# A change to a kernel

A Trainium2 kernel in raw Bass. Each change is traced through the code before it is run; then its result is given, and at the end why.

## The inputs

The reference program's inputs, by name, type and shape:

~~~text
x: float32 [8, 256, 512]
ctx_2048: float32 [8, 256, 512]
L0_xattn_time_decay: float32 [512]
L0_xattn_time_first: float32 [512]
L0_ffn_gate_w: float32 [8, 512]
L0_ffn_w1: float32 [8, 512, 2048]
L0_ffn_b1: float32 [8, 2048]
L0_ffn_w2: float32 [8, 2048, 512]
L0_ffn_b2: float32 [8, 512]
~~~

## The kernel

This version passes the check below. Parts that the changes do not touch are left out, as marked.

~~~python
from contextlib import ExitStack
import concourse.bass as bass
from concourse import mybir
P = 128
F32 = mybir.dt.float32
F16 = mybir.dt.float16
BF16 = mybir.dt.bfloat16
I32 = mybir.dt.int32
U32 = mybir.dt.uint32
ALU = mybir.AluOpType
ACT = mybir.ActivationFunctionType
AX_X = mybir.AxisListType.X
AX_XY = mybir.AxisListType.XY
LN_EPS = 1e-5
LAG_STATES = 1
LAG_INVERSE = 2
LAG_RATIO = 3
LAG_TURN_Y = 6
LAG_RESIDUAL = 7
# ... lines 20 to 25 stand in the diff
        eng.wait_ge(sem, value)
def wkv_moe_kernel(nc, x, ctx_in, time_decay, time_first, gate_w, w1, b1, w2, b2, out):
    B, T, C = x.shape
    E, _, DFF = w1.shape
    TOPK = 2
    N = B * T
    TILES = N // P
    CT = C // P
    GB = 4
    GT = GB * P
    NG = TILES // GB
    RB = GT // T
    SEG = T + 1
    FC = 512
    FT = FC // P
# ... lines 41 to 46 stand in the diff
    out_v = out.rearrange("b t c -> (b t) c").rearrange("(n p) c -> p n c", p=P)
    with ExitStack() as ctx:
        def sb(name, shape, dt):
            return ctx.enter_context(nc.sbuf_tensor(name, shape, dt))
        def sem(name):
            return ctx.enter_context(nc.semaphore(name))
        xa = sb("xa", [P, TILES, C], F32)
        xh = sb("xh", [P, CT, N], F16)
        xl = sb("xl", [P, CT, N], F16)
        stage1 = sb("stage1", [P, CT, FC], F32)
        stage2 = sb("stage2", [P, FT, C], F32)
        ident = sb("ident", [P, P], F32)
        ones = sb("ones", [P, P], F32)
        rows = sb("rows", [P, P], F32)
        b1rows = sb("b1rows", [P, P], F32)
        gate_rows = sb("gate_rows", [E, C], F32)
# ... lines 63 to 70 stand in the diff
        b1T = sb("b1T", [P, E, DFF // P], F32)
        gT = sb("gT", [P, CT, E], F32)
# ... lines 73 to 84 left out
        logits = sb("logits", [P, TILES, E], F32)
        tot = sb("tot", [P, E], F32)
        top = sb("top", [P, 8], F32)
        topi = sb("topi", [P, 8], U32)
        topf = sb("topf", [P, 8], F32)
        iota = sb("iota", [P, E], F32)
        pick = sb("pick", [P, TOPK, E], F32)
        lsel = sb("lsel", [P, TOPK, TILES], F32)
        lmax = sb("lmax", [P, TILES], F32)
        lexp = sb("lexp", [P, TOPK, TILES], F32)
# ... lines 95 to 113 stand in the diff
        TP = CT * RB * SEG
# ... lines 115 to 129 stand in the diff
        WS = CT * FC
        w1h = yb[:, 0:2 * WS].rearrange("p (a k f) -> p a k f", a=2, k=CT)
        w1l = yb[:, 2 * WS:4 * WS].rearrange("p (a k f) -> p a k f", a=2, k=CT)
        w2h = yb[:, 4 * WS:6 * WS].rearrange("p (a k f) -> p a k f", a=2, k=FT)
        w2l = yb[:, 6 * WS:8 * WS].rearrange("p (a k f) -> p a k f", a=2, k=FT)
        vb = arena_v[:, :].bitcast(F16)
        HS = NB * FT * GT
        hh = vb[:, 0:HS].rearrange("p (n k t) -> p n k t", n=NB, k=FT)
        hl = vb[:, HS:2 * HS].rearrange("p (n k t) -> p n k t", n=NB, k=FT)
        g32 = arena_t[:, 0:FT * GT].rearrange("p (k t) -> p k t", k=FT)
        b2b = arena_t[:, TU:TU + TOPK * C].rearrange("p (k c) -> p k c", k=TOPK)
        bt = arena_t[:, TU + TOPK * C:TU + 2 * TOPK * C].rearrange("p (k c) -> p k c", k=TOPK)
        ps = ctx.enter_context(nc.psum_tensor("ps", [P, 8, 512], F32))
        psK = [ps[:, 0, :], ps[:, 1, :]]
        psV = [ps[:, 2, :], ps[:, 3, :]]
        psY = ps[:, 4, :]
        psX = [ps[:, 5, :], ps[:, 6, :]]
# ... lines 147 to 158 stand in the diff
        d_out = sem("d_out")
        c_pool = sem("c_pool")
        c_id = sem("c_id")
        c_cols = sem("c_cols")
        c_rowsT = sem("c_rowsT")
# ... lines 164 to 169 stand in the diff
        bn_done = sem("bn_done")
        mv_ready = sem("mv_ready")
        lnv_done = sem("lnv_done")
        rstd_ready = sem("rstd_ready")
        nmr_ready = sem("nmr_ready")
# ... lines 175 to 183 stand in the diff
        num_done = sem("num_done")
        den_done = sem("den_done")
        lnd_done = sem("lnd_done")
        r_ready = sem("r_ready")
        y_done = sem("y_done")
# ... lines 189 to 201 left out
        rt = sem("rt")
        top_ready = sem("top_ready")
        l_ready = sem("l_ready")
        lexp_ready = sem("lexp_ready")
        rw_ready = sem("rw_ready")
        rwd_ready = sem("rwd_ready")
# ... lines 208 to 214 stand in the diff
        w2h_ready = sem("w2h_ready")
        w2l_ready = sem("w2l_ready")
        up_mm = sem("up_mm")
        g_ready = sem("g_ready")
        hh_ready = sem("hh_ready")
        hl_ready = sem("hl_ready")
        down_mm = sem("down_mm")
# ... lines 222 to 224 left out
        block = ctx.enter_context(nc.Block())
        STEPS = TILES + LAG_LOGIT
# ... lines 227 to 233 stand in the diff
                    if more:
                        early(c + par + 1, 1 - par)
                    up(c + par, par, 1)
                    down(c + par, par, 0)
                    if more:
                        prepare(c + par + 1, 1 - par)
                    if eng is pe_engine:
                        with eng.Fori(1, NB - 1) as n:
                            up(c + par, par, n + 1)
                            down(c + par, par, n)
                    else:
                        for n in range(1, NB - 1):
                            up(c + par, par, n + 1)
                            down(c + par, par, n)
# ... lines 248 to 256 stand in the diff
        @block.sync
        def _(sp):
            for t in range(GB):
                sp.dma_start(xa[:, t, :], x_v[:, t, :]).then_inc(d_x0[t], 16)
            for g in range(NG):
                if g >= 1:
# ... lines 263 to 281 stand in the diff
                load_chunk(0, j, j)
            with sp.Fori(0, CPE) as j:
                load_chunk(1, j, j + CPE)
            with sp.Fori(0, TILES) as t:
                sp.wait_ge(acc_done, t + NCH * TILES + 1)
# ... lines 287 to 289 left out
        def _(pool):
# ... lines 291 to 294 left out
            nc.gpsimd.memset(ones[:, :], 1.0).then_inc(c_pool, 1)
# ... lines 296 to 298 left out
            nc.gpsimd.memset(mask[:, :].rearrange("p (b n) -> p b n", n=SEG)[:, :, 0:2], 0.0).then_inc(c_pool, 1)
# ... lines 300 to 322 stand in the diff
                nc.gpsimd.tensor_scalar(x2n[:, t % 2, :], xa[:, t, :], nm[:, t:t + 1], rs2[:, t:t + 1],
                                        ALU.add, ALU.mult).then_inc(x2n_ready, 1)
            for s in range(STEPS):
                if at(s, LAG_RATIO) is not None:
                    ratio(at(s, LAG_RATIO))
# ... lines 328 to 334 stand in the diff
                for k in range(TOPK):
                    nc.gpsimd.tensor_tensor(bt[:, k, :], b2b[:, k, :], rw[:, k, bass.ds(t, 1)].broadcast_to([P, C]),
                                            ALU.mult).then_inc(b2_step, 1)
                pool.wait_ge(b2_step, t * 3 + 2)
                nc.gpsimd.tensor_tensor(bt[:, 0, :], bt[:, 0, :], bt[:, 1, :], ALU.add).then_inc(b2_step, 1)
# ... lines 340 to 344 left out
        def _(act):
# ... lines 346 to 358 left out
            def first_norm(t):
                g, j = divmod(t, GB)
                act.wait_ge(nmr_ready, g + 1)
                nc.scalar.activation(kn[:, g, j, :], xa[:, t, :], ACT.Identity,
                                     scale=rstd[:, t:t + 1], bias=nmr[:, t:t + 1]).then_inc(kn_ready, 1)
            def keys(u):
# ... lines 365 to 374 stand in the diff
                    wait(act, sq_done, t)
                    nc.scalar.activation(junk, xa[:, t, :], ACT.Square,
                                         bias=nm[:, t:t + 1], accum_out=ssq[:, t:t + 1]).then_inc(sq_done, 1)
                if u is not None:
                    den = ek[:, u % CT, :]
# ... lines 380 to 392 left out
            def high(t):
                act.wait_ge(x2T_ready, t + 1)
                nc.scalar.activation(xh[:, :, t * P:(t + 1) * P], psX[t % 2].rearrange("p (k n) -> p k n", k=CT),
                                     ACT.Copy, scale=X_SCALE).then_inc(xh_ready, 1)
# ... lines 397 to 399 left out
            act.wait_ge(c_cols, 1)
# ... lines 401 to 407 stand in the diff
                if at(s, LAG_SPLIT) is not None:
                    high(at(s, LAG_SPLIT))
                variance_and_inverse(at(s, LAG_RESIDUAL), at(s, LAG_INVERSE))
                g, j = s // GB + 1, s % GB
                if g < NG:
                    if j == 0:
                        first_rstd(g)
                    if j == 1 or j == 2:
                        first_norm(g * GB + 2 * (j - 1))
                        first_norm(g * GB + 2 * (j - 1) + 1)
            act.wait_ge(l_ready, 1)
            nc.scalar.activation(lexp[:, :, :], lsel[:, :, :], ACT.Exp, scale=1.0 / X_SCALE).then_inc(lexp_ready, 1)
            nc.scalar.preload_act_table(ACT.Gelu_apprx_tanh)
# ... lines 421 to 446 stand in the diff
                j = t % GB
                wait(dve, mv_ready, t - GB + 1)
# ... lines 449 to 452 left out
            def minus_mean(g):
                dve.wait_ge(rstd_ready, g + 1)
                nc.vector.scalar_tensor_tensor(nmr[:, g * GB:(g + 1) * GB], mv[:, g * GB:(g + 1) * GB, 0], -1.0,
# ... lines 456 to 474 stand in the diff
                                               accum_out=sm[:, t:t + 1]).then_inc(x1_ready, 1)
                dve.wait_ge(x1_ready, t + 1)
                nc.vector.tensor_scalar(nm[:, t:t + 1], sm[:, t:t + 1], -1.0 / C, None, ALU.mult).then_inc(nm_ready, 1)
# ... lines 478 to 491 left out
            dve.wait_ge(c_rowsT, 1)
# ... lines 493 to 505 stand in the diff
                nc.vector.tensor_copy(b1T[:, :, :].rearrange("p e f -> p (e f)"), psM[:, 128:256]).then_inc(c_ready, 1)
# ... lines 507 to 540 left out
            def link(ins):
                step[0] += 1
                ins.then_inc(rt, 1)
                dve.wait_ge(rt, step[0])
# ... lines 545 to 547 left out
            link(nc.vector.max(top[:, :], tot[:, :]))
            nc.vector.max_index(topi[:, :], top[:, :], tot[:, :]).then_inc(top_ready, 1)
# ... lines 550 to 635 stand in the diff
                    dve.wait_ge(down_mm, (c + 1) * TILES + tile + 1)
                    dve.wait_ge(b2_done, tile + 1)
                    dve.wait_ge(acc_done, c * TILES + tile + 1)
                    xt = xa[:, bass.ds(tile, 1), :].rearrange("p a c -> p (a c)")
# ... lines 640 to 648 stand in the diff
            pe.wait_ge(d_rows, 32)
# ... lines 650 to 657 left out
            def turn_k(u):
# ... lines 659 to 662 left out
                for t in range(GB):
                    last = nc.tensor.transpose(psK[j % 2][:, t * P:(t + 1) * P], kn[:, g, t, j * P:(j + 1) * P],
                                               ident[:, :])
                last.then_inc(kT_ready, 1)
            def turn_v(u):
# ... lines 668 to 674 stand in the diff
                last.then_inc(vT_ready, 1)
# ... lines 676 to 715 left out
            pe.wait_ge(lg_done, TILES)
            nc.tensor.matmul(psM[:, 128:128 + TILES * E], ones[:, :], logits[:, :, :].rearrange("p t e -> p (t e)"),
                             start=True, stop=True).then_inc(tot_mm, 1)
# ... lines 719 to 741 stand in the diff
                pe.wait_ge(hl_ready, c * (NB * FT) + n * FT + FT)
                for t in range(GB):
                    pe.wait_ge(acc_done, (c + 1) * TILES + n * GB + t - 1)
                    for f in range(FT):
                        hid_h = hh[:, bass.ds(n, 1), f, t * P:(t + 1) * P].rearrange("p a t -> p (a t)")
                        hid_l = hl[:, bass.ds(n, 1), f, t * P:(t + 1) * P].rearrange("p a t -> p (a t)")
                        nc.tensor.matmul(psB[t % 2], hid_h, w2h[:, par, f, :], start=(f == 0), stop=False)
                        nc.tensor.matmul(psB[t % 2], hid_h, w2l[:, par, f, :], start=False, stop=False)
# ... lines 750 to 756 stand in the diff
def kernel(**inputs):
# ... lines 758 to 763 left out
    for name in _INS:
        a = _np.ascontiguousarray(inputs[name])
        arrays[f"in_{name}_dram"] = a
        args.append(nc.dram_tensor(f"in_{name}_dram", a.shape, _mybir.dt.from_np(a.dtype), kind="ExternalInput").ap())
    for i, (shape, dtype) in enumerate(_OUTS):
        dt = _mybir.dt.from_np(_np.dtype(dtype))
        args.append(nc.dram_tensor(f"out_{i}_dram", shape, dt, kind="ExternalOutput").ap())
# ... lines 771 to 773 left out
~~~

## The check

Each version is built for the chip and then run in the instruction-level simulator with its race detector on. The run must end, and the outputs must be finite and agree with the reference within bounds. A version can fail by a data race, a semaphore race, a deadlock, NaN or inf, wrong values, a read of memory that it has not written, or a refusal by the build. The simulator fills memory that was never written with NaN and refuses most reads of bytes that still belong to an earlier tile.

## Change 1, to the kernel above

~~~diff
--- before.py
+++ after.py
@@ -20,6 +20,7 @@
 LAG_NORM = 8
 LAG_SPLIT = 9
 LAG_LOGIT = 10
+U_MAX = 80.0
 X_SCALE = 1024.0
 def wait(eng, sem, value):
     if not (isinstance(value, int) and value <= 0):
@@ -41,6 +42,7 @@
     CPE = DFF // FC
     NCH = TOPK * CPE
     NB = N // GT
+    HID, W2, NS = FT, FT + 1, FT + 2
     assert NB == 4 and FT == 4 and CT == 4 and GB == 4 and C == 512 and NCH % 2 == 0
     x_v = x.rearrange("b t c -> (b t) c").rearrange("(n p) c -> p n c", p=P)
     v_v = ctx_in.rearrange("b t c -> (b t) c").rearrange("(n p) c -> p n c", p=P)
@@ -63,8 +65,10 @@
         cols = sb("cols", [P, 2 * CT], F32)
         edec = sb("edec", [P, CT], F32)
         dcol = sb("dcol", [P, CT], F32)
-        um = sb("um", [P, CT], F32)
-        nup = sb("nup", [P, CT], F32)
+        bonus = sb("bonus", [P, CT], F32)
+        half = sb("half", [P, CT], F32)
+        minus_half = sb("minus_half", [P, CT], F32)
+        ebonus = sb("ebonus", [P, CT], F32)
         mask = sb("mask", [P, RB * SEG], F32)
         decay = sb("decay", [P, CT, RB * SEG], F32)
         eps = sb("eps", [P, 1], F32)
@@ -95,19 +99,18 @@
         lsum = sb("lsum", [P, TILES], F32)
         linv = sb("linv", [P, TILES], F32)
         rw = sb("rw", [P, TOPK, TILES], F32)
-        ptmp = sb("ptmp", [P, TILES, E], F32)
-        b1tmp = sb("b1tmp", [P, DFF // P, E], F32)
+        ptmp = sb("ptmp", [P, TOPK, TILES, E], F32)
+        b1tmp = sb("b1tmp", [P, TOPK, DFF // P, E], F32)
         b1c = sb("b1c", [P, TOPK, DFF // P], F32)
         mb = sb("mb", [P, TOPK], F32)
         mb2 = sb("mb2", [P, NCH], F32)
-        mx = sb("mx", [P, NCH, 2], F32)
-        q = sb("q", [P, NCH, 3], F32)
-        eb = sb("eb", [P, 2, 3], I32)
-        eh = sb("eh", [P, 2, 3], I32)
-        ei = sb("ei", [P, 2, 3], I32)
-        scale = sb("scale", [P, 2, 3], F32)
-        descale = sb("descale", [P, 2, 3], F32)
-        gsc = sb("gsc", [P, 2], F32)
+        mx = sb("mx", [P, NCH, NS], F32)
+        q = sb("q", [P, NCH, NS], F32)
+        mq = sb("mq", [P, NCH], F32)
+        eb = sb("eb", [P, 2, NS], I32)
+        scale = sb("scale", [P, 2, NS], F32)
+        descale = sb("descale", [P, 2, NS], F32)
+        gsc = sb("gsc", [P, 2, FT], F32)
         bias = sb("bias", [P, 2, FT], F32)
         rwc = sb("rwc", [P, NCH, TILES], F32)
         rwd = sb("rwd", [P, 2, TILES], F32)
@@ -115,15 +118,13 @@
         TU = CT * GT
         arena_y = sb("arena_y", [P, NG * TU], F32)
         arena_v = sb("arena_v", [P, NG * TU], F32)
-        arena_t = sb("arena_t", [P, 2 * TU + 2 * TP], F32)
+        arena_t = sb("arena_t", [P, TU + 3 * TP], F32)
         arena_s = sb("arena_s", [P, 3 * C], F32)
         kn = arena_y[:, :].rearrange("p (g t c) -> p g t c", g=NG, t=GB)
         yT = arena_y[:, :].rearrange("p (g k n) -> p g k n", g=NG, k=CT)
         vn = arena_v[:, :].rearrange("p (n c) -> p n c", c=C)
         ek = arena_t[:, 0:TU].rearrange("p (k n) -> p k n", k=CT)
-        ekv = arena_t[:, TU:2 * TU].rearrange("p (k n) -> p k n", k=CT)
-        s1 = arena_t[:, 2 * TU:2 * TU + TP].rearrange("p (k n) -> p k n", k=CT)
-        sv = arena_t[:, 2 * TU + TP:2 * TU + 2 * TP].rearrange("p (k n) -> p k n", k=CT)
+        s1, eav, sv = [arena_t[:, TU + i * TP:TU + (i + 1) * TP].rearrange("p (k n) -> p k n", k=CT) for i in range(3)]
         x2n = arena_s[:, 0:2 * C].rearrange("p (a c) -> p a c", a=2)
         junk = arena_s[:, 2 * C:3 * C]
         yb = arena_y[:, :].bitcast(F16)
@@ -147,12 +148,13 @@
         psM = ps[:, 7, :]
         psA = [ps[:, n, :] for n in range(FT)]
         psB = [ps[:, 4, :], ps[:, 5, :]]
-        psS = ps[:, 6, 0:3]
+        psS = ps[:, 6, 0:NS]
         d_x0 = [sem(f"d_x0_{t}") for t in range(GB)]
         d_x = [sem(f"d_x{g}") for g in range(1, NG)]
         d_v = [sem(f"d_v{g}") for g in range(NG)]
         d_rows = sem("d_rows")
         d_gate = sem("d_gate")
+        d_w1f = [sem(f"d_w1f{f}") for f in range(FT)]
         d_w1 = sem("d_w1")
         d_w2 = sem("d_w2")
         d_b2 = sem("d_b2")
@@ -164,6 +166,7 @@
         c_edec = sem("c_edec")
         c_dcol = sem("c_dcol")
         c_dve = sem("c_dve")
+        c_bonus = sem("c_bonus")
         c_gateT = sem("c_gateT")
         c_g3 = sem("c_g3")
         c_ready = sem("c_ready")
@@ -175,9 +178,8 @@
         kn_ready = sem("kn_ready")
         kT_ready = sem("kT_ready")
         vT_ready = sem("vT_ready")
-        ek_ready = sem("ek_ready")
+        k1_ready = sem("k1_ready")
         keys_ready = sem("keys_ready")
-        sv_in = sem("sv_in")
         v_used = sem("v_used")
         sv_ready = sem("sv_ready")
         s1_ready = sem("s1_ready")
@@ -208,7 +210,10 @@
         mx_done = sem("mx_done")
         q_ready = sem("q_ready")
         sum_ready = sem("sum_ready")
-        sc_step = sem("sc_step")
+        eb_ready = sem("eb_ready")
+        de_ready = sem("de_ready")
+        gsc_ready = sem("gsc_ready")
+        bias_ready = sem("bias_ready")
         sc_ready = sem("sc_ready")
         w1h_ready = sem("w1h_ready")
         w1l_ready = sem("w1l_ready")
@@ -227,7 +232,7 @@
         def at(s, lag):
             return s - lag if 0 <= s - lag < TILES else None
         pe_engine = nc.tensor
-        def walk_chunks(eng, up, down, early, prepare):
+        def walk_chunks(eng, up, down, early, prepare, start):
             def pair(c, last):
                 for par in range(2):
                     more = not (last and par == 1)
@@ -248,9 +253,7 @@
                     if more:
                         up(c + par + 1, 1 - par, 0)
                     down(c + par, par, NB - 1)
-            early(0, 0)
-            prepare(0, 0)
-            up(0, 0, 0)
+            start()
             with eng.Fori(0, NCH // 2 - 1) as i:
                 pair(2 * i, False)
             pair(NCH - 2, True)
@@ -263,19 +266,24 @@
                     sp.dma_start(xa[:, g * GB:(g + 1) * GB, :], x_v[:, g * GB:(g + 1) * GB, :]).then_inc(d_x[g - 1], 16)
                 sp.dma_start(vn[:, g * GB:(g + 1) * GB, :], v_v[:, g * GB:(g + 1) * GB, :]).then_inc(d_v[g], 16)
             sp.wait_ge(top_ready, 1)
-            picked = [sp.value_load(topi[0:1, k:k + 1], min_val=0, max_val=E - 1) for k in range(TOPK)]
+            picked = [sp.value_load(topi[0:1, 0:1], min_val=0, max_val=E - 1)]
+            def w1_part(k, j):
+                return w1[bass.ds(picked[k], 1), :, bass.ds(j * FC, FC)].rearrange("e (k p) f -> p (e k) f", p=P)
+            def w2_part(k, j):
+                return w2[bass.ds(picked[k], 1), bass.ds(j * FC, FC), :].rearrange("e (k p) d -> p (e k) d", p=P)
             def load_chunk(k, j, c):
-                wait(sp, w1h_ready, c)
-                wait(sp, w1l_ready, c)
-                sp.dma_start(stage1[:, :, :],
-                             w1[bass.ds(picked[k], 1), :, bass.ds(j * FC, FC)]
-                             .rearrange("e (k p) f -> p (e k) f", p=P)).then_inc(d_w1, 16)
-                wait(sp, w2h_ready, c)
-                wait(sp, w2l_ready, c)
-                sp.dma_start(stage2[:, :, :],
-                             w2[bass.ds(picked[k], 1), bass.ds(j * FC, FC), :]
-                             .rearrange("e (k p) d -> p (e k) d", p=P)).then_inc(d_w2, 16)
-            load_chunk(0, 0, 0)
+                sp.wait_ge(w1h_ready, c * FT)
+                sp.wait_ge(w1l_ready, c * FT)
+                sp.dma_start(stage1[:, :, :], w1_part(k, j)).then_inc(d_w1, 16)
+                sp.wait_ge(w2h_ready, c)
+                sp.wait_ge(w2l_ready, c)
+                sp.dma_start(stage2[:, :, :], w2_part(k, j)).then_inc(d_w2, 16)
+            for f in range(FT):
+                sp.dma_start(stage1[:, :, f * P:(f + 1) * P],
+                             w1[bass.ds(picked[0], 1), :, f * P:(f + 1) * P]
+                             .rearrange("e (k p) f -> p (e k) f", p=P)).then_inc(d_w1f[f], 16)
+            sp.dma_start(stage2[:, :, :], w2_part(0, 0)).then_inc(d_w2, 16)
+            picked.append(sp.value_load(topi[0:1, 1:2], min_val=0, max_val=E - 1))
             for k in range(TOPK):
                 sp.dma_start(b2b[:, k, :], b2[bass.ds(picked[k], 1), :].broadcast_to([P, C])).then_inc(d_b2, 16)
             with sp.Fori(1, CPE) as j:
@@ -300,23 +308,23 @@
             nc.gpsimd.memset(s1.rearrange("p k (b n) -> p (k b) n", n=SEG)[:, :, 0:1], 1.0).then_inc(c_pool, 1)
             for e in range(E):
                 nc.gpsimd.memset(iota[:, e:e + 1], float(e)).then_inc(c_pool, 1)
-            def shifted(buf, j):
-                return buf[:, j, :].rearrange("p (b n) -> p b n", n=SEG)[:, :, 0:T]
-            def sums(u):
+            def rows_of(buf, j):
+                return buf[:, j, :].rearrange("p (b n) -> p b n", n=T)
+            def padded(buf, j):
+                return buf[:, j, :].rearrange("p (b n) -> p b n", n=SEG)
+            def denominator(u):
                 j = u % CT
-                pool.wait_ge(sv_ready, u + 1)
-                num = ekv[:, j, :].rearrange("p (b n) -> p b n", n=T)
-                nc.gpsimd.tensor_tensor(num, num, shifted(sv, j), ALU.add).then_inc(num_done, 1)
+                pool.wait_ge(keys_ready, u + 1)
                 pool.wait_ge(s1_ready, u + 1)
-                den = ek[:, j, :].rearrange("p (b n) -> p b n", n=T)
-                nc.gpsimd.tensor_tensor(den, den, shifted(s1, j), ALU.add).then_inc(den_done, 1)
+                nc.gpsimd.tensor_tensor(rows_of(ek, j), rows_of(ek, j), padded(s1, j)[:, :, 0:T],
+                                        ALU.add).then_inc(den_done, 1)
             def ratio(u):
                 g, j = divmod(u, CT)
                 pool.wait_ge(r_ready, u + 1)
                 pool.wait_ge(num_done, u + 1)
                 if j == 0:
                     pool.wait_ge(kT_ready, g * CT + CT)
-                nc.gpsimd.tensor_tensor(yT[:, g, j, :], ekv[:, j, :], ek[:, j, :], ALU.mult).then_inc(y_done, 1)
+                nc.gpsimd.tensor_tensor(rows_of(yT[:, g], j), padded(eav, j)[:, :, 1:SEG], rows_of(ek, j), ALU.mult).then_inc(y_done, 1)
             def second_norm(t):
                 pool.wait_ge(rs2_ready, t + 1)
                 wait(pool, x2T_ready, t - 1)
@@ -328,7 +336,7 @@
                 if at(s, LAG_NORM) is not None:
                     second_norm(at(s, LAG_NORM))
                 if at(s, LAG_STATES) is not None:
-                    sums(at(s, LAG_STATES))
+                    denominator(at(s, LAG_STATES))
             pool.wait_ge(rw_ready, 1)
             pool.wait_ge(d_b2, 16 * TOPK)
             with pool.Fori(0, TILES) as t:
@@ -365,10 +373,10 @@
                 j = u % CT
                 act.wait_ge(kT_ready, u + 1)
                 wait(act, y_done, u - CT + 1)
-                nc.scalar.activation(ek[:, j, :], psK[j % 2], ACT.Exp, bias=um[:, j:j + 1]).then_inc(ek_ready, 1)
                 nc.scalar.activation(s1[:, j, :].rearrange("p (b n) -> p b n", n=SEG)[:, :, 1:SEG],
                                      psK[j % 2].rearrange("p (b n) -> p b n", n=T), ACT.Exp,
-                                     bias=nup[:, j:j + 1]).then_inc(keys_ready, 1)
+                                     bias=minus_half[:, j:j + 1]).then_inc(k1_ready, 1)
+                nc.scalar.activation(ek[:, j, :], psK[j % 2], ACT.Exp, bias=half[:, j:j + 1]).then_inc(keys_ready, 1)
             def variance_and_inverse(t, u):
                 if t is not None:
                     act.wait_ge(nm_ready, t + 1)
@@ -401,7 +409,8 @@
             nc.scalar.activation(edec[:, :], cols[:, 0:CT], ACT.Exp).then_inc(c_edec, 1)
             act.wait_ge(c_edec, 1)
             nc.scalar.activation(dcol[:, :], edec[:, :], ACT.Exp, scale=-1.0).then_inc(c_dcol, 1)
-            act.wait_ge(c_dve, 2)
+            act.wait_ge(c_bonus, 3)
+            nc.scalar.activation(ebonus[:, :], bonus[:, :], ACT.Exp).then_inc(c_bonus, 1)
             for s in range(STEPS):
                 if at(s, 0) is not None:
                     keys(at(s, 0))
@@ -421,26 +430,51 @@
             def early(c, par):
                 pass
             def prepare(c, par):
-                act.wait_ge(sc_ready, c + 1)
-                wait(act, up_mm, (c - 1) * NB * FT)
-                nc.scalar.activation(w1h[:, par, :, :], stage1[:, :, :], ACT.Identity,
-                                     scale=scale[:, par, 0:1]).then_inc(w1h_ready, 1)
-                wait(act, down_mm, c * TILES)
+                act.wait_ge(up_mm, (c - 1) * (NB * FT) + 1)
+                act.wait_ge(sc_ready, c + NS)
+                for f in range(FT):
+                    high_w1(par, f)
+                act.wait_ge(down_mm, c * TILES)
+                high_w2(par)
+            def high_w1(par, f):
+                nc.scalar.activation(w1h[:, par, :, f * P:(f + 1) * P], stage1[:, :, f * P:(f + 1) * P],
+                                     ACT.Identity, scale=scale[:, par, f:f + 1]).then_inc(w1h_ready, 1)
+            def high_w2(par):
                 nc.scalar.activation(w2h[:, par, :, :], stage2[:, :, :], ACT.Identity,
-                                     scale=scale[:, par, 1:2]).then_inc(w2h_ready, 1)
+                                     scale=scale[:, par, W2:W2 + 1]).then_inc(w2h_ready, 1)
             def up(c, par, n):
+                if isinstance(n, int) and n == 0:
+                    act.wait_ge(gsc_ready, c + FT)
+                    act.wait_ge(bias_ready, c + 1)
                 for f in range(FT):
                     u = c * (NB * FT) + n * FT + f
                     act.wait_ge(up_mm, u + 1)
                     wait(act, hl_ready, u - FT + 1)
-                    nc.scalar.activation(g32[:, f, :], psA[f], ACT.Gelu_apprx_tanh,
-                                         scale=gsc[:, par:par + 1],
-                                         bias=bias[:, par, f:f + 1]).then_inc(g_ready, 1)
+                    gelu(par, f)
                     act.wait_ge(g_ready, u + 1)
                     act.wait_ge(down_mm, c * TILES + n * GB + GB)
-                    nc.scalar.activation(hh[:, bass.ds(n, 1), f, :].rearrange("p a t -> p (a t)"), g32[:, f, :],
-                                         ACT.Identity, scale=scale[:, par, 2:3]).then_inc(hh_ready, 1)
-            walk_chunks(act, up, lambda c, par, n: None, early, prepare)
+                    high_hidden(par, n, f)
+            def gelu(par, f):
+                nc.scalar.activation(g32[:, f, :], psA[f], ACT.Gelu_apprx_tanh, scale=gsc[:, par, f:f + 1],
+                                     bias=bias[:, par, f:f + 1]).then_inc(g_ready, 1)
+            def high_hidden(par, n, f):
+                nc.scalar.activation(hh[:, n, f, :], g32[:, f, :], ACT.Identity,
+                                     scale=scale[:, par, HID:HID + 1]).then_inc(hh_ready, 1)
+            def start():
+                for f in range(FT):
+                    act.wait_ge(sc_ready, f + 1)
+                    high_w1(0, f)
+                act.wait_ge(bias_ready, 1)
+                for f in range(FT):
+                    act.wait_ge(gsc_ready, f + 1)
+                    act.wait_ge(up_mm, f + 1)
+                    gelu(0, f)
+                    act.wait_ge(sc_ready, HID + 1)
+                    act.wait_ge(g_ready, f + 1)
+                    high_hidden(0, 0, f)
+                act.wait_ge(sc_ready, W2 + 1)
+                high_w2(0)
+            walk_chunks(act, up, lambda c, par, n: None, early, prepare, start)
         @block.vector
         def _(dve):
             def statistics(t):
@@ -456,19 +490,24 @@
                                                rstd[:, g * GB:(g + 1) * GB], ALU.mult, ALU.mult).then_inc(nmr_ready, 1)
             def states(u):
                 j = u % CT
-                dve.wait_ge(keys_ready, u + 1)
+                dve.wait_ge(k1_ready, u + 1)
                 dve.wait_ge(vT_ready, u + 1)
                 vt = psV[j % 2].rearrange("p (b n) -> p b n", n=T)
+                s13 = s1[:, j, :].rearrange("p (b n) -> p b n", n=SEG)
+                eav3 = eav[:, j, :].rearrange("p (b n) -> p b n", n=SEG)
                 sv3 = sv[:, j, :].rearrange("p (b n) -> p b n", n=SEG)
-                s13 = s1[:, j, :].rearrange("p (b n) -> p b n", n=SEG)
-                nc.vector.tensor_copy(sv3[:, :, 0], vt[:, :, 0]).then_inc(sv_in, 1)
-                nc.vector.tensor_tensor(sv3[:, :, 1:SEG], s13[:, :, 1:SEG], vt, ALU.mult).then_inc(sv_in, 1)
-                nc.vector.tensor_tensor(ekv[:, j, :], ek[:, j, :], psV[j % 2], ALU.mult).then_inc(v_used, 1)
-                dve.wait_ge(sv_in, 2 * u + 2)
-                nc.vector.tensor_tensor_scan(sv[:, j, :], decay[:, j, :], sv[:, j, :], 0.0,
+                nc.vector.tensor_tensor(eav3[:, :, 1:SEG], s13[:, :, 1:SEG], vt, ALU.mult).then_inc(v_used, 1)
+                nc.vector.tensor_copy(eav3[:, :, 0], vt[:, :, 0]).then_inc(v_used, 1)
+                dve.wait_ge(v_used, 2 * u + 2)
+                nc.vector.tensor_tensor_scan(sv[:, j, :], decay[:, j, :], eav[:, j, :], 0.0,
                                              ALU.mult, ALU.add).then_inc(sv_ready, 1)
                 nc.vector.tensor_tensor_scan(s1[:, j, :], decay[:, j, :], s1[:, j, :], 0.0,
                                              ALU.mult, ALU.add).then_inc(s1_ready, 1)
+                dve.wait_ge(sv_ready, u + 1)
+                if u == 0:
+                    dve.wait_ge(c_bonus, 4)
+                nc.vector.scalar_tensor_tensor(eav3[:, :, 1:SEG], eav3[:, :, 1:SEG], ebonus[:, j:j + 1],
+                                               sv3[:, :, 0:T], ALU.mult, ALU.add).then_inc(num_done, 1)
             def residual(t):
                 dve.wait_ge(yT_ready, t + 1)
                 nc.vector.scalar_tensor_tensor(xa[:, t, :], psY, 1.0, xa[:, t, :], ALU.mult, ALU.add,
@@ -493,13 +532,15 @@
             nc.vector.tensor_copy(cols[:, :], psM[:, 0:2 * CT]).then_inc(c_cols, 1)
             minus_mean(0)
             dve.wait_ge(c_cols, 1)
-            nc.vector.tensor_scalar(um[:, :], cols[:, CT:2 * CT], 0.0, None, ALU.min).then_inc(c_dve, 1)
-            nc.vector.tensor_scalar(nup[:, :], cols[:, CT:2 * CT], 0.0, -1.0, ALU.max, ALU.mult).then_inc(c_dve, 1)
+            nc.vector.tensor_scalar(bonus[:, :], cols[:, CT:2 * CT], U_MAX, -U_MAX, ALU.min, ALU.max).then_inc(c_bonus, 1)
+            dve.wait_ge(c_bonus, 1)
+            nc.vector.tensor_scalar(half[:, :], bonus[:, :], 0.5, None, ALU.mult).then_inc(c_bonus, 1)
+            nc.vector.tensor_scalar(minus_half[:, :], bonus[:, :], -0.5, None, ALU.mult).then_inc(c_bonus, 1)
             dve.wait_ge(c_pool, 6 + E)
             dve.wait_ge(c_dcol, 1)
             for j in range(CT):
                 nc.vector.tensor_scalar(decay[:, j, :], mask[:, :], dcol[:, j:j + 1], None, ALU.mult).then_inc(c_dve, 1)
-            dve.wait_ge(c_dve, 2 + CT)
+            dve.wait_ge(c_dve, CT)
             def gate_parts():
                 dve.wait_ge(c_gateT, 1)
                 nc.vector.tensor_copy(gT[:, :, :], psM[:, 64:64 + CT * E].rearrange("p (k e) -> p k e", k=CT)).then_inc(c_g3, 1)
@@ -550,86 +591,145 @@
             dve.wait_ge(top_ready, 1)
             link(nc.vector.tensor_copy(topf[:, :], topi[:, :]))
             for k in range(TOPK):
-                link(nc.vector.tensor_scalar(pick[:, k, :], iota[:, :], topf[:, k:k + 1], None, ALU.is_equal))
+                nc.vector.tensor_scalar(pick[:, k, :], iota[:, :], topf[:, k:k + 1], None, ALU.is_equal).then_inc(rt, 1)
+            step[0] += TOPK
+            dve.wait_ge(rt, step[0])
             for k in range(TOPK):
-                link(nc.vector.tensor_tensor(b1tmp[:, :, :], b1T[:, :, :].rearrange("p e f -> p f e"),
-                                             pick[:, k:k + 1, :].broadcast_to([P, DFF // P, E]), ALU.mult))
-                link(nc.vector.tensor_reduce(b1c[:, k, :], b1tmp[:, :, :], AX_X, ALU.add))
-                link(nc.vector.tensor_reduce(mb[:, k:k + 1], b1c[:, k, :], AX_X, ALU.max, apply_absolute_value=True))
-                link(nc.vector.tensor_tensor(mb[:, k:k + 1], mb[:, k:k + 1], mb[:, k:k + 1], ALU.mult))
-                link(nc.vector.tensor_scalar(mb2[:, k * CPE:(k + 1) * CPE], mb[:, k:k + 1].broadcast_to([P, CPE]),
-                                             2.0, None, ALU.mult))
+                nc.vector.tensor_tensor(ptmp[:, k, :, :], logits[:, :, :],
+                                        pick[:, k:k + 1, :].broadcast_to([P, TILES, E]), ALU.mult).then_inc(rt, 1)
+            step[0] += TOPK
+            dve.wait_ge(rt, step[0])
+            link(nc.vector.tensor_reduce(lsel[:, :, :], ptmp[:, :, :, :], AX_X, ALU.add))
+            link(nc.vector.tensor_tensor(lmax[:, :], lsel[:, 0, :], lsel[:, 1, :], ALU.max))
+            for k in range(TOPK):
+                nc.vector.tensor_tensor(lsel[:, k, :], lsel[:, k, :], lmax[:, :], ALU.subtract).then_inc(l_ready, 1)
+            for k in range(TOPK):
+                nc.vector.tensor_tensor(b1tmp[:, k, :, :], b1T[:, :, :].rearrange("p e f -> p f e"),
+                                        pick[:, k:k + 1, :].broadcast_to([P, DFF // P, E]), ALU.mult).then_inc(rt, 1)
+            step[0] += TOPK
+            dve.wait_ge(rt, step[0])
+            link(nc.vector.tensor_reduce(b1c[:, :, :], b1tmp[:, :, :, :], AX_X, ALU.add))
+            def bound_b1():
+                link(nc.vector.tensor_reduce(mb[:, :], b1c[:, :, :], AX_X, ALU.max, apply_absolute_value=True))
+                link(nc.vector.scalar_tensor_tensor(mb[:, :], mb[:, :], 4.0, mb[:, :], ALU.mult, ALU.mult))
+                link(nc.vector.tensor_copy(mb2[:, :].rearrange("p (k c) -> p k c", k=TOPK),
+                                           mb[:, :].rearrange("p (k c) -> p k c", c=1).broadcast_to([P, TOPK, CPE])))
             def router_weights():
-                for k in range(TOPK):
-                    link(nc.vector.tensor_tensor(ptmp[:, :, :], logits[:, :, :],
-                                                 pick[:, k:k + 1, :].broadcast_to([P, TILES, E]), ALU.mult))
-                    link(nc.vector.tensor_reduce(lsel[:, k, :], ptmp[:, :, :], AX_X, ALU.add))
-                link(nc.vector.tensor_tensor(lmax[:, :], lsel[:, 0, :], lsel[:, 1, :], ALU.max))
-                link(nc.vector.tensor_tensor(lsel[:, 0, :], lsel[:, 0, :], lmax[:, :], ALU.subtract))
-                nc.vector.tensor_tensor(lsel[:, 1, :], lsel[:, 1, :], lmax[:, :], ALU.subtract).then_inc(l_ready, 1)
                 dve.wait_ge(lexp_ready, 1)
                 link(nc.vector.tensor_tensor(lsum[:, :], lexp[:, 0, :], lexp[:, 1, :], ALU.add))
                 link(nc.vector.reciprocal(linv[:, :], lsum[:, :]))
-                link(nc.vector.tensor_tensor(rw[:, 0, :], lexp[:, 0, :], linv[:, :], ALU.mult))
-                nc.vector.tensor_tensor(rw[:, 1, :], lexp[:, 1, :], linv[:, :], ALU.mult).then_inc(rw_ready, 1)
-                dve.wait_ge(rw_ready, 1)
                 for k in range(TOPK):
-                    for c in range(k * CPE, (k + 1) * CPE):
-                        nc.vector.tensor_copy(rwc[:, c, :], rw[:, k, :]).then_inc(rt, 1)
-                        step[0] += 1
+                    nc.vector.tensor_tensor(rw[:, k, :], lexp[:, k, :], linv[:, :], ALU.mult).then_inc(rw_ready, 1)
+                dve.wait_ge(rw_ready, TOPK)
+                for k in range(TOPK):
+                    nc.vector.tensor_copy(rwc[:, k * CPE:(k + 1) * CPE, :],
+                                          rw[:, k:k + 1, :].broadcast_to([P, CPE, TILES])).then_inc(rt, 1)
+                step[0] += TOPK
                 dve.wait_ge(rt, step[0])
+            def scales(lo, hi, par, summed):
+                dve.wait_ge(sum_ready, summed)
+                nc.vector.tensor_scalar(eb[:, par, lo:hi], psS[:, lo:hi].bitcast(I32), 1, 0x7F800000,
+                                        ALU.logical_shift_right, ALU.bitwise_and).then_inc(eb_ready, 1)
+                dve.wait_ge(eb_ready, summed)
+                nc.vector.tensor_scalar(scale[:, par, lo:hi].bitcast(I32), eb[:, par, lo:hi], -1.0,
+                                        float((268 - 64) << 23), ALU.mult, ALU.add).then_inc(sc_ready, 1)
+                return nc.vector.tensor_scalar(descale[:, par, lo:hi].bitcast(I32), eb[:, par, lo:hi],
+                                               float((64 - 14) << 23), None, ALU.add)
+            def undo_up(lo, hi, par):
+                return nc.vector.tensor_scalar(gsc[:, par, lo:hi], descale[:, par, lo:hi], 1.0 / X_SCALE, None, ALU.mult)
+            def low_w1(c, par, f):
+                dve.wait_ge(w1h_ready, c * FT + f + 1)
+                nc.vector.scalar_tensor_tensor(w1l[:, par, :, f * P:(f + 1) * P], stage1[:, :, f * P:(f + 1) * P],
+                                               scale[:, par, f:f + 1], w1h[:, par, :, f * P:(f + 1) * P],
+                                               ALU.mult, ALU.subtract).then_inc(w1l_ready, 1)
+            def low_w2(c, par):
+                dve.wait_ge(w2h_ready, c + 1)
+                nc.vector.scalar_tensor_tensor(w2l[:, par, :, :], stage2[:, :, :], scale[:, par, W2:W2 + 1],
+                                               w2h[:, par, :, :], ALU.mult, ALU.subtract).then_inc(w2l_ready, 1)
+            def copy_bias(c, par):
+                nc.vector.tensor_copy(bias[:, par, :], b1c[:, :, :].rearrange("p k f -> p (k f)")
+                                      [:, bass.ds(c * FT, FT)]).then_inc(bias_ready, 1)
+            def bound_tile(f):
+                dve.wait_ge(d_w1f[f], 16)
+                nc.vector.tensor_reduce(mx[:, 0, f:f + 1], stage1[:, :, f * P:(f + 1) * P], AX_XY, ALU.max,
+                                        apply_absolute_value=True).then_inc(mx_done, 1)
+                dve.wait_ge(mx_done, f + 1)
+                nc.vector.scalar_tensor_tensor(q[:, 0, f:f + 1], mx[:, 0, f:f + 1], 2.0, mx[:, 0, f:f + 1],
+                                               ALU.mult, ALU.mult).then_inc(q_ready, 1)
+            def scale_tile(f):
+                scales(f, f + 1, 0, f + 1).then_inc(de_ready, 1)
+                dve.wait_ge(de_ready, f + 1)
+                undo_up(f, f + 1, 0).then_inc(gsc_ready, 1)
+            def start():
+                copy_bias(0, 0)
+                bound_tile(0)
+                scale_tile(0)
+                for f in range(1, FT):
+                    bound_tile(f)
+                    low_w1(0, 0, f - 1)
+                    scale_tile(f)
+                low_w1(0, 0, FT - 1)
+                bound_b1()
+                dve.wait_ge(q_ready, FT)
+                nc.vector.tensor_reduce(mq[:, 0:1], q[:, 0, 0:FT], AX_X, ALU.max).then_inc(mx_done, 1)
+                dve.wait_ge(mx_done, FT + 1)
+                nc.vector.scalar_tensor_tensor(q[:, 0, HID:HID + 1], mq[:, 0:1], 2.0 * C * CT, mb2[:, 0:1],
+                                               ALU.mult, ALU.add).then_inc(q_ready, 1)
+                scales(HID, HID + 1, 0, HID + 1).then_inc(de_ready, 1)
+                dve.wait_ge(d_w2, 16)
+                nc.vector.tensor_reduce(mx[:, 0, W2:W2 + 1], stage2[:, :, :], AX_XY, ALU.max,
+                                        apply_absolute_value=True).then_inc(mx_done, 1)
+                dve.wait_ge(mx_done, FT + 2)
+                nc.vector.scalar_tensor_tensor(q[:, 0, W2:W2 + 1], mx[:, 0, W2:W2 + 1], 2.0, mx[:, 0, W2:W2 + 1],
+                                               ALU.mult, ALU.mult).then_inc(q_ready, 1)
+                router_weights()
+                up(0, 0, 0)
+                scales(W2, NS, 0, NS).then_inc(de_ready, 1)
+                dve.wait_ge(de_ready, NS)
+                low_w2(0, 0)
             def early(c, par):
-                dve.wait_ge(d_w1, c * 16 + 16)
-                nc.vector.tensor_reduce(mx[:, bass.ds(c, 1), 0], stage1[:, :, :], AX_XY, ALU.max,
+                dve.wait_ge(d_w1, c * 16)
+                count = FT + 2 + (c - 1) * 3
+                nc.vector.tensor_reduce(mx[:, bass.ds(c, 1), 0:FT].rearrange("p a c -> p (a c)"),
+                                        stage1[:, :, :].rearrange("p k (f u) -> p f k u", f=FT), AX_XY, ALU.max,
                                         apply_absolute_value=True).then_inc(mx_done, 1)
                 dve.wait_ge(d_w2, c * 16 + 16)
-                nc.vector.tensor_reduce(mx[:, bass.ds(c, 1), 1], stage2[:, :, :], AX_XY, ALU.max,
+                nc.vector.tensor_reduce(mx[:, bass.ds(c, 1), W2], stage2[:, :, :], AX_XY, ALU.max,
                                         apply_absolute_value=True).then_inc(mx_done, 1)
-                dve.wait_ge(mx_done, c * 3 + 2)
-                mc = mx[:, bass.ds(c, 1), :].rearrange("p a c -> p (a c)")
-                nc.vector.tensor_tensor(q[:, bass.ds(c, 1), 0:2].rearrange("p a c -> p (a c)"), mc, mc,
-                                        ALU.mult).then_inc(mx_done, 1)
-                dve.wait_ge(mx_done, c * 3 + 3)
-                nc.vector.scalar_tensor_tensor(q[:, bass.ds(c, 1), 2], q[:, bass.ds(c, 1), 0], 2.0 * C * CT,
+                dve.wait_ge(mx_done, count + 2)
+                def columns(buf, lo, hi):
+                    return buf[:, bass.ds(c, 1), lo:hi].rearrange("p a c -> p (a c)")
+                count_q = NS + (c - 1) * 3
+                nc.vector.scalar_tensor_tensor(columns(q, 0, FT), columns(mx, 0, FT), 2.0, columns(mx, 0, FT),
+                                               ALU.mult, ALU.mult).then_inc(q_ready, 1)
+                nc.vector.scalar_tensor_tensor(columns(q, W2, NS), columns(mx, W2, NS), 2.0, columns(mx, W2, NS),
+                                               ALU.mult, ALU.mult).then_inc(q_ready, 1)
+                dve.wait_ge(q_ready, count_q + 1)
+                nc.vector.tensor_reduce(mq[:, bass.ds(c, 1)], columns(q, 0, FT), AX_X, ALU.max).then_inc(mx_done, 1)
+                dve.wait_ge(mx_done, count + 3)
+                nc.vector.scalar_tensor_tensor(columns(q, HID, HID + 1), mq[:, bass.ds(c, 1)], 2.0 * C * CT,
                                                mb2[:, bass.ds(c, 1)], ALU.mult, ALU.add).then_inc(q_ready, 1)
             def prepare(c, par):
-                def row(buf):
-                    return buf[:, par, :]
-                def small(k, ins):
-                    ins.then_inc(sc_step, 1)
-                    dve.wait_ge(sc_step, c * SMALL + k)
-                SMALL = 8
-                dve.wait_ge(sum_ready, c + 1)
-                wait(dve, g_ready, c * NB * FT - NB * FT)
-                wait(dve, hl_ready, c * NB * FT - NB * FT)
-                nc.vector.tensor_copy(bias[:, par, :], b1c[:, :, :].rearrange("p k f -> p (k f)")
-                                      [:, bass.ds(c * FT, FT)]).then_inc(sc_step, 1)
-                small(2, nc.vector.tensor_scalar(row(eb), psS.bitcast(I32), 23, None, ALU.logical_shift_right))
-                small(3, nc.vector.tensor_scalar(row(eh), row(eb), 129.0, None, ALU.add))
-                small(4, nc.vector.tensor_scalar(row(eb), row(eh), 1, None, ALU.logical_shift_right))
-                small(5, nc.vector.tensor_scalar(row(ei), row(eb), -1.0, 268.0, ALU.mult, ALU.add))
-                small(6, nc.vector.tensor_scalar(row(scale).bitcast(I32), row(ei), 23, None, ALU.logical_shift_left))
-                small(7, nc.vector.tensor_scalar(row(eh), row(eb), -14.0, None, ALU.add))
-                small(8, nc.vector.tensor_scalar(row(descale).bitcast(I32), row(eh), 23, None, ALU.logical_shift_left))
-                nc.vector.tensor_scalar(gsc[:, par:par + 1], descale[:, par, 0:1], 1.0 / X_SCALE, None,
-                                        ALU.mult).then_inc(sc_ready, 1)
-                dve.wait_ge(w1h_ready, c + 1)
-                nc.vector.scalar_tensor_tensor(w1l[:, par, :, :], stage1[:, :, :], scale[:, par, 0:1],
-                                               w1h[:, par, :, :], ALU.mult, ALU.subtract).then_inc(w1l_ready, 1)
-                dve.wait_ge(w2h_ready, c + 1)
-                nc.vector.scalar_tensor_tensor(w2l[:, par, :, :], stage2[:, :, :], scale[:, par, 1:2],
-                                               w2h[:, par, :, :], ALU.mult, ALU.subtract).then_inc(w2l_ready, 1)
+                dve.wait_ge(g_ready, (c - 1) * (NB * FT) + 1)
+                dve.wait_ge(hl_ready, (c - 1) * (NB * FT) + 1)
+                copy_bias(c, par)
+                scales(0, NS, par, c + NS).then_inc(de_ready, 1)
+                dve.wait_ge(de_ready, c + NS)
+                undo_up(0, FT, par).then_inc(gsc_ready, 1)
+                for f in range(FT):
+                    low_w1(c, par, f)
+                low_w2(c, par)
             def up(c, par, n):
                 for f in range(FT):
                     dve.wait_ge(hh_ready, c * (NB * FT) + n * FT + f + 1)
                     nc.vector.scalar_tensor_tensor(hl[:, bass.ds(n, 1), f, :].rearrange("p a t -> p (a t)"),
-                                                   g32[:, f, :], scale[:, par, 2:3],
+                                                   g32[:, f, :], scale[:, par, HID:HID + 1],
                                                    hh[:, bass.ds(n, 1), f, :].rearrange("p a t -> p (a t)"),
                                                    ALU.mult, ALU.subtract).then_inc(hl_ready, 1)
             def down(c, par, n):
                 if n == 0:
                     nc.vector.tensor_scalar(rwd[:, par, :], rwc[:, bass.ds(c, 1), :].rearrange("p a c -> p (a c)"),
-                                            descale[:, par, 1:2], descale[:, par, 2:3], ALU.mult, ALU.mult).then_inc(rwd_ready, 1)
+                                            descale[:, par, HID:HID + 1], descale[:, par, W2:W2 + 1], ALU.mult, ALU.mult).then_inc(rwd_ready, 1)
                     dve.wait_ge(rwd_ready, c + 1)
                 for t in range(GB):
                     tile = n * GB + t
@@ -640,9 +740,8 @@
                     nc.vector.scalar_tensor_tensor(xt, psB[t % 2],
                                                    rwd[:, par, tile:tile + 1],
                                                    xt, ALU.mult, ALU.add).then_inc(acc_done, 1)
-            router_weights()
             dve.sem_inc(acc_done, TILES)
-            walk_chunks(dve, up, down, early, prepare)
+            walk_chunks(dve, up, down, early, prepare, start)
         @block.tensor
         def _(pe):
             pe.wait_ge(c_id, 1)
@@ -668,7 +767,7 @@
                 g, j = divmod(u, CT)
                 if j == 0:
                     pe.wait_ge(d_v[g], 16)
-                wait(pe, v_used, u - 1)
+                wait(pe, v_used, 2 * u - 2)
                 for t in range(GB):
                     last = nc.tensor.transpose(psV[j % 2][:, t * P:(t + 1) * P], vn[:, g * GB + t, j * P:(j + 1) * P],
                                                ident[:, :])
@@ -719,23 +818,36 @@
             def early(c, par):
                 pass
             def prepare(c, par):
-                pe.wait_ge(q_ready, c + 1)
+                pe.wait_ge(q_ready, NS + c * 3)
                 nc.tensor.matmul(psS, ones[:, :], q[:, bass.ds(c, 1), :].rearrange("p a c -> p (a c)"),
                                  start=True, stop=True).then_inc(sum_ready, 1)
+            def sum_one(col):
+                pe.wait_ge(q_ready, col + 1)
+                nc.tensor.matmul(psS[:, col:col + 1], ones[:, :], q[:, 0, col:col + 1],
+                                 start=True, stop=True).then_inc(sum_ready, 1)
+            def up_tile(par, n, f):
+                def tokens(part, k):
+                    return part[:, k, bass.ds(n * GT, GT)]
+                for k in range(CT):
+                    a_h = w1h[:, par, k, f * P:(f + 1) * P]
+                    a_l = w1l[:, par, k, f * P:(f + 1) * P]
+                    nc.tensor.matmul(psA[f], a_h, tokens(xh, k), start=(k == 0), stop=False)
+                    nc.tensor.matmul(psA[f], a_h, tokens(xl, k), start=False, stop=False)
+                    last = nc.tensor.matmul(psA[f], a_l, tokens(xh, k), start=False, stop=(k == CT - 1))
+                last.then_inc(up_mm, 1)
             def up(c, par, n):
                 if isinstance(n, int) and n == 0:
-                    pe.wait_ge(w1l_ready, c + 1)
-                def tokens(part, k):
-                    return part[:, k, bass.ds(n * GT, GT)]
+                    pe.wait_ge(w1l_ready, c * FT + FT)
                 for f in range(FT):
                     wait(pe, g_ready, c * (NB * FT) + n * FT + f - FT + 1)
-                    for k in range(CT):
-                        a_h = w1h[:, par, k, f * P:(f + 1) * P]
-                        a_l = w1l[:, par, k, f * P:(f + 1) * P]
-                        nc.tensor.matmul(psA[f], a_h, tokens(xh, k), start=(k == 0), stop=False)
-                        nc.tensor.matmul(psA[f], a_h, tokens(xl, k), start=False, stop=False)
-                        last = nc.tensor.matmul(psA[f], a_l, tokens(xh, k), start=False, stop=(k == CT - 1))
-                    last.then_inc(up_mm, 1)
+                    up_tile(par, n, f)
+            def start():
+                sum_one(0)
+                for f in range(FT):
+                    sum_one(f + 1)
+                    pe.wait_ge(w1l_ready, f + 1)
+                    up_tile(0, 0, f)
+                sum_one(W2)
             def down(c, par, n):
                 if isinstance(n, int) and n == 0:
                     pe.wait_ge(w2l_ready, c + 1)
@@ -750,7 +862,7 @@
                         last = nc.tensor.matmul(psB[t % 2], hid_l, w2h[:, par, f, :], start=False, stop=(f == FT - 1))
                     last.then_inc(down_mm, 1)
             pe.sem_inc(down_mm, TILES)
-            walk_chunks(pe, up, down, early, prepare)
+            walk_chunks(pe, up, down, early, prepare, start)
 _INS = ['x', 'ctx_2048', 'L0_xattn_time_decay', 'L0_xattn_time_first', 'L0_ffn_gate_w', 'L0_ffn_w1', 'L0_ffn_b1',
         'L0_ffn_w2', 'L0_ffn_b2']
 _OUTS = [((8, 256, 512), 'float32')]
~~~

### Trace

**Step 1. The diff in order.**
- Constants: `U_MAX`; `HID, W2, NS` = 4, 5, 6.
- SBUF: `um`/`nup` become `bonus`, `half`, `minus_half`, `ebonus`. `ptmp`, `b1tmp`, `mx`, `q`, `eb`, `scale`, `descale` and `gsc` grow; `mq` is new; `eh` and `ei` go.
- `arena_t` is now `ek` plus `s1`, `eav`, `sv`. `psS` is bank 6, columns 0:6.
- Semaphores: `d_w1f`, `c_bonus`, `k1_ready`, `eb_ready`, `de_ready`, `gsc_ready`, `bias_ready` added; `ek_ready`, `sv_in`, `sc_step` removed.
- `walk_chunks` takes `start`.
- Sync: chunk 0 of w1 arrives in four parts; `load_chunk` counts change.
- Pool: `denominator` replaces `sums`; `ratio` reads `eav`.
- Scalar: `keys` order, `prepare`, `up`, `start`.
- Vector: `states`, bonus columns, routing, `router_weights`, scale arithmetic, `start`, `early`, `prepare`.
- Tensor: `turn_v` count, `prepare`, `sum_one`, `up_tile`, `start`.

**Step 2. Shapes and arena.** N = 2048, TILES = 16, CT = FT = 4, SEG = 257, TP = 4·2·257 = 2056, TU = 2048. `arena_t` is 2048 + 6168 = 8216 floats against 8208 before. `b2b` and `bt` end at float 4096, inside it. Growth elsewhere is about 1 KiB. Some allocations are left out, so no total can be formed.

**Step 3. States.** Could `eav[j]` be overwritten while Pool reads it for u−4? Vector waits `k1_ready >= u+1`. Scalar issues that activation only after `y_done >= u-CT+1`, which covers `ratio(u-4)`. `v_used` rises by 2 per trip, and both writes finish before the scan through `wait_ge(v_used, 2*u+2)`. For u = 2, `turn_v` needs 2u−2 = 2, exactly the completion of u = 0. The numerator waits `sv_ready >= u+1`, and at u = 0 `c_bonus >= 4` covers `ebonus`. Pool reads `s1` after `s1_ready` and `ek` after `keys_ready`. The algebra keeps exp(k+b/2)/exp(k−b/2) = exp(b), and the numerator's exp(k−b/2)·exp(b) agrees.

**Step 4. Bonus counters.** Vector makes three `c_bonus` increments and Scalar waits for 3, then adds the fourth. Before the fourth, 3 can be reached only with all three writes done. `half` and `minus_half` are therefore complete before `keys`.

**Step 5. Scale arithmetic.** Formerly the exponent was (E+129)>>1 = ((E+1)>>1)+64. Now `q` is doubled, so E' = E+1, and the shift and mask leave (E'>>1)<<23. The constants 268−64 and 64−14 restore both former values. Multiples of 2^23 with an eight-bit factor are exact in fp32. `mb` uses 4.0 where 2.0 stood, matching the doubling.

**Step 6. Start counts and bank 6.** `sum_one(1)` needs `q_ready >= 2`. Vector issues that increment after `scale_tile(0)`, whose `wait_ge(eb_ready, 1)` shows the PSUM read finished. The same holds for columns 2 to 5. `w1l_ready` 1 to 4 gates `up_tile`. Column HID needs `q_ready` 5, which comes after `low_w1(0,0,3)`. Scalar has by then issued all four `high_w1`, so no cycle appears. Scalar's `gelu(0,0)` precedes its wait `sc_ready >= 5`, which Vector reaches without `hh_ready`. Vector's `up(0,0,0)` then needs only `hh_ready` 1 to 4, and W2 follows as `sc_ready` 6.

**Step 7. Later chunks.** At c = 1, `mx_done` starts at 6, reaches 8 and then 9. `q_ready` goes 6, 8, 9, and Tensor waits 6+3 = 9. `eb_ready`, `sc_ready`, `de_ready` and `sum_ready` all reach 7 = c+NS. `gsc_ready` is 5 = c+FT. At c = 2, `count` is 9 and `q_ready` ends at 12. With DFF = 2048, the last chunk c = 7 waits `q_ready` 27 = 6+21. For the loads, `d_w1` is c·16 since chunk 0 uses `d_w1f`, and `d_w2` is c·16+16. `wait_ge(w1h_ready, c*FT)` frees `stage1`.

**Step 8. Routing and `l_ready`.** The removed code ran the first subtraction through `link`, which waited for it, and only the second carried `.then_inc(l_ready, 1)`. One increment meant both rows were finished. The new code is:

`nc.vector.tensor_tensor(lsel[:, k, :], lsel[:, k, :], lmax[:, :], ALU.subtract).then_inc(l_ready, 1)` for k = 0 and 1.

Does the consumer now wait for 2? Scalar's lines lie between two hunks and are unchanged: `act.wait_ge(l_ready, 1)`, then `nc.scalar.activation(lexp[:, :, :], lsel[:, :, :], ACT.Exp, ...)`. The wait passes when k = 0 completes. The activation reads `lsel[:, 1, :]`, which the k = 1 subtraction writes. Nothing else orders them: Scalar has no other wait there on `rt` or on later Vector work. The overview in the Trainium skill says that engines run in parallel and synchronize only through semaphores. This is an unordered write and read of 16 floats per partition.

**Step 9. Does queue order save it?** The order of Vector's two subtractions says nothing about Scalar's start. It only settles that value 1 means row 0. A semaphore race is therefore not the fit: the increments are ordered on one engine, while the data access is uncovered.

**Step 10. `rw_ready`.** The same shape recurs. Both rows of `rw` now increment `rw_ready`, and Vector itself waits `TOPK`. Pool keeps `pool.wait_ge(rw_ready, 1)`, shown as context in a hunk, and then reads `rw[:, k, bass.ds(t, 1)]` for k = 0 and 1. Its `d_b2` wait is about a DMA and does not cover row 1. This is a second unordered pair, met later.

**Step 11. Other batched increments.** `pick`, `ptmp`, `b1tmp` and `rwc` add TOPK to `step[0]` and wait on the full count, so those close.

**Step 12. Weighing.** The `lsel` pair comes first and is unordered on every schedule; a race detector should name it even if timing would give right numbers. The `rw` pair follows. No deadlock or refusal was found before them. The forecast is a data race on `lsel` between the second Vector subtraction and Scalar's Exp.

Verdict before the run: it fails with a data race (chance of passing: 4 in 100).

### Result

The version failed with a data race.

~~~text
RaceCondition: Single-core race (core 0)
READ(lsel) without proper synchronization with prior op WRITE(lsel) which is DVE instruction #207, but this READ is only synchronized with DVE instructions through #206.
Prior Instruction I-1673 : DVE TensorTensor out=[dt.float32@lsel_set+16:[[32, 128], [1, 16]]] in=[dt.float32@lsel_set+16:[[32, 128], [1, 16]], dt.float32@lmax_set:[[16, 128], [1, 16]]] op=AluOpType.subtract  update:S[l_ready]++1
Current Instruction I-730 : ACT Activation wait:S[l_ready]>=1 out=[dt.float32@lexp_set:[[32, 128], [1, 32]]] in=[dt.float32@lsel_set:[[32, 128], [1, 32]], 0, 0.0009765625, 0] func=ActivationFunctionType.Exp  update:S[lexp_ready]++1
~~~

## Trying a fix

Step 8 found this fault. The message's prior write is Vector's k = 1 subtraction, DVE #207, at `lsel_set+16`; `wait:S[l_ready]>=1` covers only #206. Scalar must wait for `TOPK`. Pool's `rw_ready` wait from step 10 has the same slip and takes the same count.

~~~diff
--- before.py
+++ after.py
@@ -338,5 +338,5 @@
                 if at(s, LAG_STATES) is not None:
                     denominator(at(s, LAG_STATES))
-            pool.wait_ge(rw_ready, 1)
+            pool.wait_ge(rw_ready, TOPK)
             pool.wait_ge(d_b2, 16 * TOPK)
             with pool.Fori(0, TILES) as t:
@@ -425,5 +425,5 @@
                         first_norm(g * GB + 2 * (j - 1))
                         first_norm(g * GB + 2 * (j - 1) + 1)
-            act.wait_ge(l_ready, 1)
+            act.wait_ge(l_ready, TOPK)
             nc.scalar.activation(lexp[:, :, :], lsel[:, :, :], ACT.Exp, scale=1.0 / X_SCALE).then_inc(lexp_ready, 1)
             nc.scalar.preload_act_table(ACT.Gelu_apprx_tanh)
~~~

Each semaphore receives exactly `TOPK` = 2 increments, both from Vector, so reaching 2 shows both rows written. Neither second write depends on Scalar's `lexp` or Pool's later work in a way that closes a cycle. No space changes. The first race stopped the run before the expert phase, so a second fault in the chunk counts, in the scale arithmetic or on a left-out line could still show; the printed counts close. Chance of passing: 85 in 100.

The patched version passed the check.

The pass confirms the `lsel` repair. The `rw_ready` hunk was not run alone, so the run does not prove it was needed, though step 10 finds it open. The patch cures the fault and adds only order that the reads need; nothing of the change is given up, since both subtractions still issue without a `link` between them. No further place to mend shows in the printed lines. The patched version was not run on a chip.

## Why change 1 failed

The deciding rule is the one step 8 takes from the Trainium skill's overview: engines order shared data only through semaphores, so a wait must reach a count that shows every write it stands for finished. In the passing kernel `link` waited for the first subtraction before the second raised `l_ready`, so the value 1 covered both rows. A chip would be exposed too (not run): Exp could take row 1 before `lmax` is subtracted.

The trace in hindsight. The forecast before the first run was right, and step 8 decided it. Step 7 is incomplete where it says that `wait_ge(w1h_ready, c*FT)` frees `stage1`: Vector's `low_w1` also reads `stage1`, after `w1h_ready`, so it is freed only with the `sp.wait_ge(w1l_ready, c * FT)` that stands beside it. Step 10's second fault, Pool's `rw_ready` wait of 1, was not reached by the failing run, and the patched version no longer has it. That version's pass also supports the closures on bank 6, `eav`, the bonus columns and the chunk counts, in the simulator only.

To carry over. When a change alters how many increments stand for the same data, as where a linked producer followed by one signalling producer becomes a loop in which each instruction increments the semaphore, recount every wait on that semaphore, on all engines, including consumer lines that the diff leaves unchanged.
